# A change to a kernel

A Trainium2 kernel in raw Bass for eight cores. Each change is traced through the code before it is run; then its result is given, and at the end why.

## The inputs

From the reference program:

~~~python
kernel_name = 'mk_prb_d1_jaxref_2048_4272fd'
def setup_inputs(seed: int = 0):
    np.random.seed(seed)
    _w = jnp.asarray
    def _L0_attn_setup():
        import jax, jax.numpy as jnp
        import numpy as np
        HIDDEN = 2048
        HEADS = 16
        HEAD_DIM = HIDDEN // HEADS
        key = jax.random.key(seed)
        ks = jax.random.split(key, 9)
        B, S = (2, 2048)
        x = jax.random.normal(ks[0], (B, S, HIDDEN), dtype=jnp.float32)
        scale = 1.0 / np.sqrt(HIDDEN)
        Wq = jax.random.normal(ks[1], (HIDDEN, HIDDEN), dtype=jnp.float32) * scale
        Wk = jax.random.normal(ks[2], (HIDDEN, HIDDEN), dtype=jnp.float32) * scale
        Wv = jax.random.normal(ks[3], (HIDDEN, HIDDEN), dtype=jnp.float32) * scale
        Wo = jax.random.normal(ks[4], (HIDDEN, HIDDEN), dtype=jnp.float32) * scale
        bq = jnp.zeros((HIDDEN,), dtype=jnp.float32)
        bk = jnp.zeros((HIDDEN,), dtype=jnp.float32)
        bv = jnp.zeros((HIDDEN,), dtype=jnp.float32)
        bo = jnp.zeros((HIDDEN,), dtype=jnp.float32)
        return {'x': x, 'Wq': Wq, 'bq': bq, 'Wk': Wk, 'bk': bk, 'Wv': Wv, 'bv': bv, 'Wo': Wo, 'bo': bo}
    _L0_attn_in = _L0_attn_setup()
    def _L0_ffn_setup():
        import jax, jax.numpy as jnp
        import numpy as np
        TOP_K = 2
        EPS = 1e-06
        key = jax.random.key(seed)
        ks = jax.random.split(key, 5)
        B, S, D, E = (4, 2048, 2048, 8)
        sd = 1.0 / np.sqrt(D)
        return {'x': jax.random.normal(ks[0], (B, S, D), jnp.float32), 'router_w': jax.random.normal(ks[1], (D, E), jnp.float32) * sd, 'router_b': jnp.zeros((E,), jnp.float32), 'expert_w': jax.random.normal(ks[2], (E, D, D), jnp.float32) * sd, 'expert_b': jnp.zeros((E, D), jnp.float32), 'proj_w': jax.random.normal(ks[3], (D, D), jnp.float32) * sd, 'proj_b': jnp.zeros((D,), jnp.float32), 'norm_w': jnp.ones((D,), jnp.float32)}
    _L0_ffn_in = _L0_ffn_setup()
    _d = {
        "L0_attn_x": _L0_attn_in["x"],
        "L0_attn_Wq": _L0_attn_in["Wq"],
        "L0_attn_bq": _L0_attn_in["bq"],
        "L0_attn_Wk": _L0_attn_in["Wk"],
        "L0_attn_bk": _L0_attn_in["bk"],
        "L0_attn_Wv": _L0_attn_in["Wv"],
        "L0_attn_bv": _L0_attn_in["bv"],
        "L0_attn_Wo": _L0_attn_in["Wo"],
        "L0_attn_bo": _L0_attn_in["bo"],
        "L0_ffn_router_w": _L0_ffn_in["router_w"],
        "L0_ffn_router_b": _L0_ffn_in["router_b"],
        "L0_ffn_expert_w": _L0_ffn_in["expert_w"],
        "L0_ffn_expert_b": _L0_ffn_in["expert_b"],
        "L0_ffn_proj_w": _L0_ffn_in["proj_w"],
        "L0_ffn_proj_b": _L0_ffn_in["proj_b"],
        "L0_ffn_norm_w": _L0_ffn_in["norm_w"],
    }
    _x0 = _d["L0_attn_x"]
    _d["L0_attn_x"] = jax.random.normal(jax.random.fold_in(jax.random.key(seed), 1), (8, 2048, 2048), dtype=_x0.dtype)
    del _x0
    return _d
~~~

## The kernel

This version passes the check below. Parts that the changes do not touch are left out, as marked.

~~~python
import numpy as np
import ml_dtypes
from contextlib import ExitStack
import concourse.bass as bass
import concourse.mybir as mybir
from concourse.bass_utils import run_bass_kernel_spmd
F32 = mybir.dt.float32
BF16 = mybir.dt.bfloat16
I32 = mybir.dt.int32
AF = mybir.ActivationFunctionType
ALU = mybir.AluOpType
AX = mybir.AxisListType
PE = mybir.EngineType.PE
NEG = -1e30
S, D, NH, E, HD = 2048, 2048, 16, 8, 128
NT = S // 128
ND = D // 128
NC4 = D // 512
QSCALE = 1.0 / float(np.sqrt(HD))
EPS_LN, EPS_RMS = 1e-5, 1e-6
NS = (2 * S + E * 127) // 128
NV = NC4 * NT
NG = NV + 2 * NH * NC4
def qk_group(n):
    m = n - NV
    chunk, r = divmod(m, 16)
    return NC4 + chunk, r // 4, r % 4, chunk % 2
def by_vector(n):
    return n < NT or (n >= NV and n % 2 == 0)
def evicted(n):
    return sum(1 for m in range(n + 1) if by_vector(m) == by_vector(n))
EVICTED = [evicted(n) for n in range(NG)]
XG_AFTER = {NV + 1 + 3 * s: s for s in range(NS)}
NSTEP = NH * NT
PHASES = NC4
MOE_MM = ND + 1
WINDOWS = (70.0, 135.0, 135.0, 135.0, 40.0)
def step_weight(i):
    return 1.2 + 0.28 * (i + 1)
def phase_steps():
    total = sum(step_weight(g % NT) for g in range(NSTEP))
    own = (total - sum(WINDOWS)) / PHASES
    bounds = []
    for ph in range(PHASES):
        at = sum(WINDOWS[:ph + 1]) + ph * own
        bounds += [at, at + own]
    marks, acc, g = [], 0.0, 0
    for at in bounds:
        while acc < at:
            acc += step_weight(g % NT)
            g += 1
        marks.append(g)
    return [(marks[2 * ph], marks[2 * ph + 1]) for ph in range(PHASES)]
def moe_schedule():
    out = [[[], [], []] for _ in range(NSTEP + 4)]
    for ph, (lo, hi) in enumerate(phase_steps()):
        total, places, done = NS * MOE_MM, 3 * (hi - lo), 0
        for n in range(places):
            upto = total * (n + 1) // places
            for u in range(done, upto):
                out[lo + n // 3][n % 3].append((ph * NS + u // MOE_MM, u % MOE_MM))
            done = upto
        assert done == total
    return out
MOE = moe_schedule()
NM = PHASES * NS
FIN = [[[m for m, j in part if j == MOE_MM - 1] for part in step] for step in MOE]
BEGUN, DONE = {}, {}
# ... lines 69 to 75 left out
def tgroups(g):
    return 1 if g % NT < 8 else 2
UBASE = [sum(tgroups(x) for x in range(g)) for g in range(NSTEP + 1)]
def longs(g):
    return sum(1 for x in range(g) if tgroups(x) == 2)
def build_program():
    nc = bass.Bass("TRN2", target_bir_lowering=False)
    def ext(name, shape, dt=F32):
        return nc.dram_tensor(name, shape, dt, kind="ExternalInput").ap()
    def internal(name, shape, dt):
        return nc.dram_tensor(name, shape, dt, kind="Internal").ap()
    dx = ext("x", [S, D])
    dwv = ext("wv", [NC4, 128, ND * 512])
    dwqk = ext("wqk", [2 * NC4, 128, ND * 512])
    dew = ext("ew", [NC4 * ND, 128, E * 512])
    dwo = ext("wo", [8, 128, 2 * D])
    dpw = ext("pw", [8, 128, 2 * D])
    dcols = ext("cols", [128, 3 * NH])
    dbo, dpb, dnw = ext("bo", [1, D]), ext("pb", [1, D]), ext("nw", [1, D])
    drw = ext("rw", [128, ND * E])
    drb = ext("rb", [1, E])
    deb = ext("eb", [E, D])
    dcb = ext("cb", [128, 512], BF16)
    dcf = ext("cf", [128, 200])
    dout = nc.dram_tensor("out", [S, D], F32, kind="ExternalOutput").ap()
# ... lines 101 to 104 left out
    dpo = internal("po", [16, 128, 2 * D], BF16)
    dy = internal("y", [NS * 128, D], BF16)
    dcat = internal("cat", [NH, 128, S], BF16)
    es = ExitStack()
    def sb(name, shape, dt, where=es, **kw):
        return where.enter_context(nc.sbuf_tensor(name, shape, dt, **kw))
    def ps(name, shape, dt, where):
        return where.enter_context(nc.psum_tensor(name, shape, dt))
# ... lines 113 to 119 left out
    epsr = sb("epsr", [128, 1], F32)
    wt1 = sb("wt1", [128, NT], F32)
    wt2 = sb("wt2", [128, NT], F32)
    sl1 = sb("sl1", [128, NT], I32)
    sl2 = sb("sl2", [128, NT], I32)
    idx = sb("idx", [128, NS], I32)
    eoff = sb("eoff", [128, 40], I32)
    oht = sb("oht", [128, 40], BF16)
    nmax = sb("nmax", [128, 4], F32)
    nsec = sb("nsec", [128, 2], F32)
    rsum = sb("rsum", [128, 4], F32)
    cor = sb("cor", [128, 2], F32)
    den2 = sb("den2", [128, 2], F32)
# ... lines 133 to 140 left out
    xt = [sb(f"xt{i}", [128, D], F32, es_x, side="right") for i in range(4)]
    xn = [sb(f"xn{i}", [128, D], BF16, es_x, side="right") for i in range(3)]
# ... lines 143 to 147 left out
    s_rb = sb("s_rb", [128, E], F32, es_x, side="right")
    def rt(name, n, dt=F32):
        return sb("r_" + name, [128, n], dt, es_x, side="right")
    lg, eq, cc, oh1, oh2, l2, pos = (rt(n, 128) for n in ("lg", "eq", "cc", "oh1", "oh2", "l2", "pos"))
    mx1, mx2, rr, dd, ex, den = (rt(n, NT) for n in ("mx1", "mx2", "rr", "dd", "ex", "den"))
    msel = rt("msel", 128, BF16)
    tot, acc, cmp1, cmp2 = rt("tot", 128), rt("acc", 136), rt("cmp1", 128), rt("cmp2", 320)
    te, bse, bs128, eot, eof = rt("te", 8), rt("bse", 9), rt("bs128", 8), rt("eot", 40), rt("eof", 40)
    sf1, sf2 = rt("sf1", NT), rt("sf2", NT)
    ge, hf1, hf2, rf1, rf2 = rt("ge", NT * 40), rt("hf1", NT), rt("hf2", NT), rt("rf1", NT), rt("rf2", NT)
    lo = rt("lo", 40)
    es_s = ExitStack()
    wr = [sb(f"wr{i}", [128, ND * 512], BF16, es_s) for i in range(3)]
    gst = [sb(f"gst{i}", [128, 512], BF16, es_s) for i in range(4)]
# ... lines 162 to 165 left out
    psR = ps("psR", [128, 512], F32, es_p)
    psG = [ps(f"psG{i}", [128, 512], F32, es_p) for i in range(5)]
    es_p.close()
    es_s.close()
    es_x.close()
    es_w = ExitStack()
    W = [sb(f"W{j}", [128, E * 512], BF16, es_w, side="right") for j in range(ND)]
    es_a = ExitStack()
    qt, kt, vt = [], [], []
    for i in range(2):
        for held, name in ((qt, "qt"), (kt, "kt"), (vt, "vt")):
            held.append(sb(f"{name}{i}", [128, S], BF16, es_a))
    pr = [sb(f"pr{i}", [128, S], BF16, es_a) for i in range(3)]
    pt = [sb(f"pt{i}", [128, ND * 256], BF16, es_a) for i in range(2)]
# ... lines 180 to 182 left out
    ebs = [sb(f"ebs{i}", [128, 512], BF16, es_a) for i in range(2)]
# ... lines 184 to 186 left out
    psP = ps("psP", [128, 1024], BF16, es_q)
    psO = ps("psO", [128, 512], F32, es_q)
    psM = [ps(f"psM{i}", [128, 512], F32, es_q) for i in range(2)]
    es_q.close()
    es_a.close()
    es_e = ExitStack()
    yb = [sb(f"yb{i}", [128, D], F32, es_e) for i in range(2)]
    cat = sb("cat_s", [128, NH * 256], BF16, es_e)
    cT = sb("cT", [128, D], BF16, es_e)
    xb = [sb(f"xb{i}", [128, D], F32, es_e) for i in range(2)]
    nwb = sb("nwb", [128, D], BF16, es_e)
    pbb = sb("pbb", [128, D], BF16, es_e)
    y1 = sb("y1", [128, D], BF16, es_e)
    y2 = sb("y2", [128, D], BF16, es_e)
    tmp = sb("tmp", [128, D], F32, es_e)
    comb = sb("comb", [128, D], BF16, es_e)
# ... lines 203 to 208 left out
    def sem(name):
        return es.enter_context(nc.semaphore(name))
    d_cb, d_c, d_rw = sem("d_cb"), sem("d_c"), sem("d_rw")
    d_w0 = [sem(f"d_w0{i}") for i in range(4)]
    d_x = [sem(f"d_x{i}") for i in range(4)]
    d_wr = [sem(f"d_wr{i}") for i in range(3)]
    d_xgr = [sem(f"d_xgr{i}") for i in range(4)]
    d_po, d_pw, d_wo = sem("d_po"), sem("d_pw"), sem("d_wo")
    d_W = [sem(f"d_W{j}") for j in range(ND)]
    d_q = [sem(f"d_q{i}") for i in range(2)]
    d_k = [sem(f"d_k{i}") for i in range(2)]
    d_v = [sem(f"d_v{i}") for i in range(2)]
    d_xgt = [sem(f"d_xgt{i}") for i in range(3)]
    d_eb = [sem(f"d_eb{i}") for i in range(2)]
    d_y, d_nw, d_pb, d_bo = sem("d_y"), sem("d_nw"), sem("d_pb"), sem("d_bo")
    d_yb = [sem(f"d_yb{i}") for i in range(2)]
    d_xb = [sem(f"d_xb{i}") for i in range(2)]
    d_cat = sem("d_cat")
    s_xn = [sem(f"s_xn{i}") for i in range(3)]
    s_g = [sem(f"s_g{i}") for i in range(4)]
    s_xg = [sem(f"s_xg{i}") for i in range(2)]
    s_y = [sem(f"s_y{i}") for i in range(3)]
    s_ot = [sem(f"s_ot{i}") for i in range(2)]
    s_out = [sem(f"s_out{i}") for i in range(2)]
    p_xT, p_rt, p_g = sem("p_xT"), sem("p_rt"), sem("p_g")
    p_rank, p_tok, p_xg = sem("p_rank"), sem("p_tok"), sem("p_xg")
    p_s, p_t, p_pv, p_moe, p_w = sem("p_s"), sem("p_t"), sem("p_pv"), sem("p_moe"), sem("p_w")
    p_c, p_prj, p_o = sem("p_c"), sem("p_prj"), sem("p_o")
    v_ms, v_bn, v_bmu, v_xT, v_dd = sem("v_ms"), sem("v_bn"), sem("v_bmu"), sem("v_xT"), sem("v_dd")
    v_sel, v_oh, v_idx, v_eo, v_g, v_xg = (sem("v_sel"), sem("v_oh"), sem("v_idx"), sem("v_eo"), sem("v_g"),
                                           sem("v_xg"))
    v_max, v_sc, v_pt, v_y = sem("v_max"), sem("v_sc"), sem("v_pt"), sem("v_y")
    v_comb, v_c, v_prj, v_ssq, v_z, v_out = (sem("v_comb"), sem("v_c"), sem("v_prj"), sem("v_ssq"), sem("v_z"),
# ... lines 242 to 247 left out
    def g_sem(n):
        return v_g if by_vector(n) else a_g
    def xnT8(jg, t):
        return xnT.ap().rearrange("p (j t) -> p j t", j=ND)[:, jg * 8:(jg + 1) * 8, t * 128:(t + 1) * 128]
    def three(ap, n):
        return ap.rearrange("p (a b) -> p a b", b=n)
    def pw_rows(j, c):
        return W[j // 2][:, (j % 2) * D + c * 512:(j % 2) * D + (c + 1) * 512]
    def wo_rows(j, c):
        return W[8 + j // 2][:, (j % 2) * D + c * 512:(j % 2) * D + (c + 1) * 512]
    def sync_program(q):
        q.dma_start(out=xt[0][:], in_=dx[0:128, :]).then_inc(d_x[0], 16)
        q.dma_start(out=cb[:], in_=dcb).then_inc(d_cb, 16)
        q.dma_start(out=xt[1][:], in_=dx[128:256, :]).then_inc(d_x[1], 16)
        q.dma_start(out=xt[2][:], in_=dx[256:384, :]).then_inc(d_x[2], 16)
        q.dma_start(out=cf[:], in_=dcf).then_inc(d_c, 16)
# ... lines 264 to 267 left out
        def group_store(n):
            q.wait_ge(g_sem(n), EVICTED[n])
            if n < NV:
                c, t = divmod(n, NT)
                to = dv[t * 128:(t + 1) * 128, c * 512:(c + 1) * 512]
            else:
                chunk, hl, nk, key = qk_group(n)
                h = (chunk - NC4) // 2 * 4 + hl
                to = dqk[key * NH + h, :, nk * 512:(nk + 1) * 512]
            q.dma_start(out=to, in_=gst[n % 4][:]).then_inc(s_g[n % 4], 16)
        def head_load(h):
            b = h % 2
            q.dma_start(out=qt[b][:], in_=dqk[h]).then_inc(d_q[b], 16)
            q.dma_start(out=kt[b][:], in_=dqk[NH + h]).then_inc(d_k[b], 16)
            q.dma_start(out=three(vt[b].ap(), 128),
                        in_=dv[:, h * 128:(h + 1) * 128].rearrange("(t p) d -> p t d", p=128)
                        ).then_inc(d_v[b], 16)
# ... lines 285 to 307 left out
        for r in range(2):
            q.wait_ge(s_xg[r], 16 * ((NS + 1 - r) // 2))
        def xg_load(m):
            q.dma_start(out=xgt[m % 3][:], in_=dxg[m % NS]).then_inc(d_xgt[m % 3], 16)
        def y_store(m):
            s, c = m % NS, m // NS
            q.wait_ge(v_y, m + 1)
            q.dma_start(out=dy[s * 128:(s + 1) * 128, c * 512:(c + 1) * 512], in_=ys[m % 3][:]
                        ).then_inc(s_y[m % 3], 16)
        for m in range(3):
            xg_load(m)
        for g in range(NSTEP):
            for part in FIN[g]:
                for m in part:
                    if m + 3 < NM:
                        q.wait_ge(p_moe, m + 1)
                        xg_load(m + 3)
                    if m:
                        y_store(m - 1)
            if g % NT == 4 and 1 <= g // NT < NH - 1:
                h = g // NT + 1
                q.wait_ge(p_s, UBASE[(h - 1) * NT])
                q.wait_ge(p_pv, (h - 1) * 8)
                head_load(h)
            if g == DONE[NM - 1][0]:
                y_store(NM - 1)
                q.wait_ge(d_po, 16 * 16)
                for j in range(ND):
                    q.wait_ge(p_w, PHASES * ND - ND + j + 1)
                    q.dma_start(out=W[j][:], in_=dpo[j]).then_inc(d_pw if j < 8 else d_wo, 16)
        def cat_load(b):
            q.dma_start(out=three(cat.ap(), 256),
                        in_=dcat[:, :, b * 256:(b + 1) * 256].rearrange("h d t -> d h t")).then_inc(d_cat, 16)
        def x_load(t):
            q.dma_start(out=xb[t % 2][:], in_=dx[t * 128:(t + 1) * 128, :]).then_inc(d_xb[t % 2], 16)
        q.wait_ge(s_ot[0], 16 * NH * 4)
        q.wait_ge(s_ot[1], 16 * NH * 4)
        cat_load(0)
        x_load(0)
        x_load(1)
        for t in range(NT):
            if t % 2 and t + 1 < NT:
                q.wait_ge(p_o, (t + 1) * NC4)
                cat_load((t + 1) // 2)
# ... lines 352 to 358 left out
    def pool_program(q):
        def weights(n):
            if n >= 3:
                q.wait_ge(p_g, 16 * (n - 2))
            of = dwv[n] if n < NC4 else dwqk[n - NC4]
            q.dma_start(out=wr[n % 3][:], in_=of, max_dma_last_dim=2048).then_inc(d_wr[n % 3], 16)
        def experts(k):
            q.dma_start(out=W[k % ND][:], in_=dew[k], max_dma_last_dim=2048).then_inc(d_W[k % ND], 16)
        def gather(s):
            if s >= 4:
                q.wait_ge(p_xg, 2 * (s - 3))
            q.indirect_dma_start(out=xgr[s % 4][:], out_offset=None, in_=dxn[:, :],
                                 in_offset=bass.IndirectOffsetOnAxis(ap=idx[:, s:s + 1], axis=0)
                                 ).then_inc(d_xgr[s % 4], 16)
        q.dma_start(out=s_rw[:], in_=drw).then_inc(d_rw, 16)
# ... lines 374 to 387 left out
        q.wait_ge(v_eo, 1)
        for k in range(8):
            for s in range(5 * k, min(5 * k + 5, NS)):
                gather(s)
            if 6 + k < 12:
                weights(6 + k)
            experts(8 + k)
        q.wait_ge(p_g, NG)
        for j in range(8):
            experts(j)
        for r in range(4):
            q.wait_ge(s_g[r], 16 * NG // 4)
        for r in range(2):
            q.wait_ge(s_xg[r], 16 * ((NS + 1 - r) // 2))
        for b in range(2):
            q.memset(ebs[b][:], 0.0)
        q.drain()
        for c in range(NC4):
            if c >= 2:
                q.wait_ge(p_moe, (c - 1) * NS)
            q.dma_start(out=ebs[c % 2][0:E, :], in_=deb[:, c * 512:(c + 1) * 512]).then_inc(d_eb[c % 2], 16)
            if c:
                for j in range(ND):
                    q.wait_ge(p_w, (c - 1) * ND + j + 1)
                    experts(c * ND + j)
            for k in range(4 * c, 4 * c + 4):
                q.wait_ge(p_moe, c * NS + 2 + 8 * (k % 4))
                q.dma_start(out=dpo[k], in_=dpw[k] if k < 8 else dwo[k - 8], max_dma_last_dim=2048).then_inc(d_po, 16)
        for r in range(3):
            q.wait_ge(s_y[r], 16 * ((NM + 2 - r) // 3))
        def rows(t):
            for y, sl in ((y1, sl1), (y2, sl2)):
                q.indirect_dma_start(out=y[:], out_offset=None, in_=dy[:, :],
                                     in_offset=bass.IndirectOffsetOnAxis(ap=sl[:, t:t + 1], axis=0)
                                     ).then_inc(d_y, 16)
        def residual(t):
            q.dma_start(out=yb[t % 2][:], in_=dxn[t * 128:(t + 1) * 128, :]).then_inc(d_yb[t % 2], 16)
        def with_bias(t):
            q.wait_ge(d_yb[t % 2], 16 * (t // 2 + 1))
            q.tensor_tensor(yb[t % 2][:], yb[t % 2][:], pbb[:], ALU.add).then_inc(g_y0, 1)
        def input_bias(t):
            q.wait_ge(d_xb[t % 2], 16 * (t // 2 + 1))
            q.tensor_tensor(xb[t % 2][:], xb[t % 2][:], bob[:], ALU.add)
        rows(0)
        q.wait_ge(a_o, NSTEP // 2)
        residual(0)
        q.wait_ge(s_ot[0], 16 * NH * 4)
        q.wait_ge(s_ot[1], 16 * NH * 4)
        q.dma_start(out=pbb[:], in_=dpb.partition_broadcast(128)).then_inc(d_pb, 16)
        residual(1)
# ... lines 438 to 445 left out
        for t in range(NT):
# ... lines 447 to 452 left out
            q.drain()
            q.tensor_tensor(xb[t % 2][:], xb[t % 2][:], yb[t % 2][:], ALU.add).then_inc(g_zx, 1)
            q.drain()
            if t + 2 < NT:
# ... lines 457 to 459 left out
    def pe_program(q):
        q.wait_ge(d_cb, 16)
        def transpose8(to, of, jg):
            for u in range(8):
                j = jg * 8 + u
                mm = q.transpose(to[:, u * 128:(u + 1) * 128], of[:, j * 128:(j + 1) * 128], ident)
            return mm
        def xn_transposes(t):
            q.wait_ge(a_xn, t + 1)
            for jg in range(2):
                if t:
                    q.wait_ge(v_xT if jg == 0 else a_xT, t)
                transpose8(psT[jg], xn[t % 3], jg).then_inc(p_xT, 1)
        def wait_chunk(c):
            q.wait_ge(d_wr[c % 3], 16 * (c // 3 + (c % 3 > 0)))
        def begin_group(n):
            if n >= 5:
                q.wait_ge(g_sem(n - 5), EVICTED[n - 5])
        def v_group(n):
            c, t = divmod(n, NT)
            begin_group(n)
            for j in range(ND):
                if n == 0 and j % 4 == 0:
                    q.wait_ge(d_w0[j // 4], 16)
                mm = q.matmul(psG[n % 5][:, :], xnT[:, j * S + t * 128:j * S + (t + 1) * 128],
                              wr[c % 3][:, j * 512:(j + 1) * 512], start=j == 0, stop=j == ND - 1)
            mm.then_inc(p_g, 1)
        xn_transposes(0)
        q.wait_ge(d_rw, 16)
        for t in range(NT):
# ... lines 490 to 493 left out
            for j in range(ND):
                mm = q.matmul(psR[:, t * E:(t + 1) * E], xnT[:, j * S + t * 128:j * S + (t + 1) * 128],
                              s_rw[:, j * E:(j + 1) * E], start=j == 0, stop=j == ND - 1)
            mm.then_inc(p_rt, 1)
            v_group(t)
        for c in range(1, NC4):
            wait_chunk(c)
            for t in range(NT):
# ... lines 502 to 506 left out
                if c == 1 and t == 14:
                    q.wait_ge(v_oh, 1)
                    for k in range(2):
                        for u in range(NT):
                            mm = q.matmul(psR[:, 384:464], xt[k][:, u * 128:(u + 1) * 128],
                                          xt[2 + k][:, u * 80:(u + 1) * 80], start=k + u == 0,
                                          stop=k == 1 and u == NT - 1)
                    mm.then_inc(p_tok, 1)
        for n in range(NV, NG):
            chunk, hl, nk, key = qk_group(n)
# ... lines 517 to 519 left out
            for j in range(ND):
                mm = q.matmul(psG[n % 5][:, :], wr[chunk % 3][:, j * 512 + hl * 128:j * 512 + (hl + 1) * 128],
                              xnT[:, j * S + nk * 512:j * S + (nk + 1) * 512],
                              start=j == 0, stop=j == ND - 1)
            mm.then_inc(p_g, 1)
            if n in XG_AFTER:
                s = XG_AFTER[n]
                q.wait_ge(d_xgr[s % 4], 16 * (s // 4 + 1))
                for jg in range(2):
                    if s:
                        q.wait_ge(v_xg if jg == 0 else a_xg, s)
                    transpose8(psT[jg], xgr[s % 4], jg).then_inc(p_xg, 1)
        q.wait_ge(v_g, sum(1 for n in range(NG) if by_vector(n)))
        q.wait_ge(a_g, sum(1 for n in range(NG) if not by_vector(n)))
        q.wait_ge(v_xg, NS)
        q.wait_ge(a_xg, NS)
        q.wait_ge(v_eo, 1)
        place = {}
        def load_expert(m):
            place[m] = nc.values_load(eoff[0:1, m % NS:m % NS + 1], engines=[PE], min_val=0,
                                      max_val=(E - 1) * 512,
                                      skip_runtime_bounds_check_because="seven is the largest expert kept")
        def moe(units):
            for m, j in units:
                ph, s = divmod(m, NS)
                if j == 0:
                    if m == 0:
                        load_expert(0)
                    if m + 1 < NM:
                        load_expert(m + 1)
                    if m >= 2:
                        q.wait_ge(v_y, m - 1)
                    q.wait_ge(d_xgt[m % 3], 16 * (m // 3 + 1))
                    place[m, "x2"] = q.lower_val(place[m] * 2)
                if s == 0 and j < ND:
                    q.wait_ge(d_W[j], 16 * (ph + 1))
                if j == ND:
                    if s == 0:
                        q.wait_ge(d_eb[ph % 2], 16 * (ph // 2 + 1))
                    q.matmul(psM[m % 2][:, :], oht[:, s:s + 1].to_broadcast([128, 128]), ebs[ph % 2][:],
                             start=False, stop=True).then_inc(p_moe, 1)
                    for reg in (q.lower_val(place[m]), place.pop((m, "x2"))):
                        nc.free_register(reg)
                    place.pop(m)
                    continue
                mm = q.matmul(psM[m % 2][:, :], xgt[m % 3][:, j * 128:(j + 1) * 128],
                              W[j][:, bass.ds(place[m], 512)], start=j == 0, stop=False)
                if s == NS - 1:
                    mm.then_inc(p_w, 1)
                reg = place[m, "x2"]
                nc.free_register(reg.__class__(name=mm.ins.ins[0].regref, engine=PE))
        def scores(g, half):
            h, i = divmod(g, NT)
            u = UBASE[g] + half
            o = u % 2 * 1024
            if u >= 2:
                q.wait_ge(a_exp, u - 1)
            if i == 0:
                q.wait_ge(d_q[h % 2], 16 * (h // 2 + 1))
                q.wait_ge(d_k[h % 2], 16 * (h // 2 + 1))
            row = qt[h % 2][:, i * 128:(i + 1) * 128]
            end = min(i + 1, 8 * half + 8)
            diagonal = end == i + 1
            for k in range(8 * half, end, 4):
                n = min(4, end - k) * 128
                to = o + (k - 8 * half) * 128
                mm = q.matmul(psS[:, to:to + n], row, kt[h % 2][:, k * 128:k * 128 + n], start=True,
                              stop=k + 4 < end or not diagonal)
            if diagonal:
                to = o + (i - 8 * half) * 128
                mm = q.matmul(psS[:, to:to + 128], ident, cmask, start=False, stop=True)
            mm.then_inc(p_s, 1)
        def probs(g, k):
            i = g % NT
            if k == 0:
                q.wait_ge(v_sc, g + 1)
                if g:
                    q.wait_ge(a_pt, g)
            else:
                q.wait_ge(v_pt, longs(g + 1))
            for u in range(min(8, i + 1 - 8 * k)):
                mm = q.transpose(psP[:, u * 128:(u + 1) * 128],
                                 pr[g % 3][:, (8 * k + u) * 128:(8 * k + u + 1) * 128], ident)
            mm.then_inc(p_t, 1)
        def values(k):
            h, a = divmod(k, 8)
# ... lines 606 to 617 left out
            q.matmul(psO[:, 128:256], vt[h % 2][:, last * 128:(last + 1) * 128],
                     pt[k % 2][:, last * 256 + 128:(last + 1) * 256], start=False, stop=True).then_inc(p_pv, 1)
        for g in range(NSTEP + 3):
            if g < NSTEP:
# ... lines 622 to 633 left out
        q.wait_ge(a_o, NSTEP // 2)
        q.wait_ge(v_y, NM)
        def comb_transposes(t):
            q.wait_ge(v_comb, t + 1)
            for jg in range(2):
                if t:
                    q.wait_ge(v_c if jg == 0 else a_c, t)
                transpose8(psC[jg], comb, jg).then_inc(p_c, 1)
        def begin_projection(n):
            if n >= 6:
                t, c = divmod(n - 6, 2 * NC4)
                if c < NC4:
                    q.wait_ge(v_prj, t * NC4 + c + 1)
                else:
                    q.wait_ge(v_out, t * NC4 + c - NC4 + 1)
        comb_transposes(0)
        q.wait_ge(d_pw, 16 * 8)
        for t in range(NT):
            q.wait_ge(v_c, t + 1)
            q.wait_ge(a_c, t + 1)
            for c in range(NC4):
                n = t * 2 * NC4 + c
                begin_projection(n)
                for j in range(ND):
                    mm = q.matmul(psE[n % 6][:, :], cT[:, j * 128:(j + 1) * 128], pw_rows(j, c),
                                  start=j == 0, stop=j == ND - 1)
                mm.then_inc(p_prj, 1)
            if t == 0:
                q.wait_ge(d_wo, 16 * 8)
            if t % 2 == 0:
                q.wait_ge(d_cat, 16 * (t // 2 + 1))
            for c in range(NC4):
                n = t * 2 * NC4 + NC4 + c
# ... lines 667 to 669 left out
                for j in range(ND):
                    mm = q.matmul(psE[n % 6][:, :], cat[:, j * 256 + (t % 2) * 128:j * 256 + (t % 2 + 1) * 128],
                                  wo_rows(j, c), start=j == 0, stop=j == ND - 1)
                mm.then_inc(p_o, 1)
    def vector_program(q):
        q.memset(epsc[:], EPS_LN).then_inc(v_ms, 1)
        q.memset(epsr[:], EPS_RMS).then_inc(v_ms, 1)
        def xT_out(t):
            q.wait_ge(p_xT, 2 * t + 1)
            q.tensor_copy(xnT8(0, t), three(psT[0].ap(), 128)).then_inc(v_xT, 1)
        def v_first(n):
            q.wait_ge(p_g, n + 1)
            if n >= 4:
                q.wait_ge(s_g[n % 4], 16 * (n // 4))
            q.tensor_copy(gst[n % 4][:], psG[n % 5][:, :]).then_inc(v_g, 1)
        def stats(t):
            q.wait_ge(d_x[t % 4], 16 * (t // 4 + 1))
            for c in range(4):
                q.bn_stats(bst[:, t % 2 * 24 + c * 6:t % 2 * 24 + (c + 1) * 6], xt[t % 4][:, c * 512:(c + 1) * 512])
            q.drain()
            q.bn_aggr(mv[:, 2 * (t % 2):2 * (t % 2) + 2], bst[:, t % 2 * 24:t % 2 * 24 + 24]).then_inc(v_bn, 1)
# ... lines 691 to 709 left out
        v_first(NT - 1)
        def wide(ap):
            return ap.unsqueeze(2).to_broadcast([128, NT, E])
        def across(ap):
            return ap.unsqueeze(1).to_broadcast([128, NT, E])
        def pick(of, mx, oh):
            q.tensor_reduce(mx[:], three(of[:], E), AX.X, ALU.max)
            q.drain()
            q.tensor_tensor(three(eq[:], E), three(of[:], E), wide(mx[:]), ALU.is_equal)
            q.drain()
            q.tensor_tensor(three(cc[:], E), three(eq[:], E), across(c_w8), ALU.mult)
            q.drain()
            q.tensor_reduce(rr[:], three(cc[:], E), AX.X, ALU.max)
            q.drain()
            q.tensor_tensor(three(oh[:], E), three(cc[:], E), wide(rr[:]), ALU.is_equal)
            q.drain()
# ... lines 726 to 731 left out
        pick(l2, mx2, oh2)
        q.tensor_tensor(msel[:], oh1[:], oh2[:], ALU.add).then_inc(v_sel, 1)
        q.tensor_tensor(dd[:], mx2[:], mx1[:], ALU.subtract).then_inc(v_dd, 1)
        q.memset(acc[:, 0:E], 0.0)
# ... lines 736 to 790 left out
                                ALU.is_equal, ALU.mult)
        q.drain().then_inc(v_oh, 1)
        q.tensor_reduce(eot[:], three(cmp2[:], E), AX.X, ALU.add)
        q.drain()
        q.tensor_scalar_min(eot[:], eot[:], float(E - 1))
        q.drain()
        q.tensor_scalar_mul(eof[:], eot[:], 512.0)
        q.tensor_scalar(oht[:], eot[:], c_p, None, ALU.is_equal)
        q.drain()
        q.tensor_copy(eoff[:], eof[:])
        q.drain().then_inc(v_eo, 1)
        q.wait_ge(p_tok, 1)
        q.tensor_copy(lo[:], psR[:, 384:424])
# ... lines 804 to 827 left out
        def row_max(g, half):
            i, b = g % NT, g % 2
            u = UBASE[g] + half
            o, n = u % 2 * 1024, (min(i + 1, 8 * half + 8) - 8 * half) * 128
            q.wait_ge(p_s, u + 1)
            if half == 0:
                q.tensor_reduce(nmax[:, 2 * b:2 * b + 1], psS[:, o:o + n], AX.X, ALU.max, negate=True
# ... lines 835 to 840 left out
        def scale(g):
            i, b = g % NT, g % 2
            q.wait_ge(a_exp, UBASE[g + 1])
            if tgroups(g) == 1:
                q.reciprocal(rrec[:, 2 * b:2 * b + 1], rsum[:, 2 * b:2 * b + 1])
# ... lines 846 to 860 left out
        def products(tiles):
            for m in tiles:
                q.wait_ge(a_th, m + 1)
                if m >= 3:
                    q.wait_ge(s_y[m % 3], 16 * (m // 3))
                q.scalar_tensor_tensor(ys[m % 3][:], th[m % 2][:], 1.0, psM[m % 2][:, :], ALU.add, ALU.mult
                                       ).then_inc(v_y, 1)
        def probs_out(g):
            k, r = divmod(g, 2)
            q.wait_ge(p_t, UBASE[g] + 1)
            if k >= 2 and r == 0:
                q.wait_ge(p_pv, k - 1)
            q.tensor_copy(three(pt[k % 2].ap(), 256)[:, 0:8, r * 128:(r + 1) * 128], three(psP.ap(), 128)
                          ).then_inc(v_pt, 1)
        def combine(t):
            q.wait_ge(a_tmp, t + 1)
            q.wait_ge(d_y, 32 * (t + 1))
            if t:
                q.wait_ge(p_c, 2 * t)
            q.scalar_tensor_tensor(comb[:], y2[:], wt2[:, t:t + 1], tmp[:], ALU.mult, ALU.add).then_inc(v_comb, 1)
        for g in range(NSTEP + 2):
            if g < NSTEP:
# ... lines 883 to 895 left out
        def cT_out(t):
            q.wait_ge(p_c, 2 * t + 1)
            if t:
                q.wait_ge(p_prj, t * NC4)
            q.tensor_copy(cT[:, 0:1024], psC[0][:]).then_inc(v_c, 1)
        def projected(t, c):
            q.wait_ge(p_prj, t * NC4 + c + 1)
            q.tensor_tensor(yb[t % 2][:, c * 512:(c + 1) * 512], yb[t % 2][:, c * 512:(c + 1) * 512],
                            psE[(t * 2 * NC4 + c) % 6][:, :], ALU.add).then_inc(v_prj, 1)
        def row_stats(t, c):
            q.bn_stats(est[:, c * 6:(c + 1) * 6], yb[t % 2][:, c * 512:(c + 1) * 512])
        def mean_square(t):
            b = t % 2
            q.bn_aggr(emv[:, 2 * b:2 * b + 2], est[:])
            q.drain()
            q.scalar_tensor_tensor(msq[:, b:b + 1], emv[:, 2 * b:2 * b + 1], emv[:, 2 * b:2 * b + 1],
                                   emv[:, 2 * b + 1:2 * b + 2], ALU.mult, ALU.add).then_inc(v_ssq, 1)
        def normed(t):
            b = t % 2
            q.wait_ge(a_rstd, t + 1)
            q.scalar_tensor_tensor(yb[b][:], yb[b][:], rstd[:, b:b + 1], nwb[:], ALU.mult, ALU.mult
                                   ).then_inc(v_z, 1)
        cT_out(0)
        for t in range(NT):
# ... lines 920 to 934 left out
            for c in range(NC4):
                q.wait_ge(p_o, t * NC4 + c + 1)
                q.tensor_tensor(xb[t % 2][:, c * 512:(c + 1) * 512], xb[t % 2][:, c * 512:(c + 1) * 512],
                                psE[(t * 2 * NC4 + NC4 + c) % 6][:, :], ALU.add).then_inc(v_out, 1)
    def scalar_program(q):
        def xT_out(t):
            q.wait_ge(p_xT, 2 * t + 2)
            q.copy(xnT8(1, t), three(psT[1].ap(), 128)).then_inc(a_xT, 1)
        def v_out(n):
            q.wait_ge(p_g, n + 1)
            if n >= 4:
                q.wait_ge(s_g[n % 4], 16 * (n // 4))
            q.copy(gst[n % 4][:], psG[n % 5][:, :]).then_inc(a_g, 1)
        def deviation(t):
            b = t % 2
            q.wait_ge(v_bn, t + 1)
            q.activation(lnv[:, b:b + 1], mv[:, 2 * b + 1:2 * b + 2], AF.Ln, bias=epsc[:])
            q.drain()
            q.activation(rsig[:, b:b + 1], lnv[:, b:b + 1], AF.Exp, scale=-0.5).then_inc(a_rs, 1)
# ... lines 954 to 972 left out
        for n in range(NT, NG):
            if n < NV:
                v_out(n)
            elif not by_vector(n):
# ... lines 977 to 981 left out
                q.activation(gst[n % 4][:], psG[n % 5][:, :], AF.Identity, bias=bias,
                             scale=1.0 if key else QSCALE).then_inc(a_g, 1)
            if n in XG_AFTER:
                s = XG_AFTER[n]
# ... lines 986 to 989 left out
        def tanhs(tiles):
            for m in tiles:
                q.wait_ge(p_moe, m + 1)
                if m >= 2:
                    q.wait_ge(v_y, m - 1)
                q.activation(th[m % 2][:], psM[m % 2][:, :], AF.Tanh, scale=0.5).then_inc(a_th, 1)
        def exps(g, half):
# ... lines 997 to 1003 left out
            elif g >= 3:
                q.wait_ge(p_t, UBASE[g - 2])
            q.activation(pr[g % 3][:, lo:hi], psS[:, o:o + hi - lo], AF.Exp,
                         bias=nmax[:, 2 * b + half:2 * b + half + 1],
                         accum_out=rsum[:, 2 * b + half:2 * b + half + 1]).then_inc(a_exp, 1)
        def probs_out(g):
            k, r = divmod(g, 2)
            if g == 0:
                for n in range(4):
                    q.wait_ge(s_g[n], 16 * NG // 4)
                for n in range(2):
                    q.wait_ge(s_xg[n], 16 * ((NS + 1 - n) // 2))
            lo, hi = 8 * (tgroups(g) - 1), g % NT + 1
            q.wait_ge(p_t, UBASE[g + 1])
            if k >= 2 and r == 0:
                q.wait_ge(p_pv, k - 1)
            q.copy(three(pt[k % 2].ap(), 256)[:, lo:hi, r * 128:(r + 1) * 128],
                   three(psP[:, 0:(hi - lo) * 128], 128)).then_inc(a_pt, 1)
        def scaled(t):
            q.wait_ge(d_y, 32 * (t + 1))
            if t:
                q.wait_ge(v_comb, t)
            q.activation(tmp[:], y1[:], AF.Copy, scale=wt1[:, t:t + 1]).then_inc(a_tmp, 1)
        for g in range(NSTEP + 4):
# ... lines 1028 to 1041 left out
            if g >= 5 and g % 2 == 1:
                k = (g - 5) // 2
                h, a = divmod(k, 8)
                q.wait_ge(a_o, k + 1)
                q.dma_start(out=dcat[h, :, a * 256:(a + 1) * 256], in_=ot[k % 2][:]).then_inc(s_ot[k % 2], 16)
            if 4 <= g < NSTEP + 4 and g % 2 == 0:
                k = (g - 4) // 2
                h = k // 8
                q.wait_ge(p_pv, k + 1)
                if k >= 2:
                    q.wait_ge(s_ot[k % 2], 16 * (k // 2))
                q.activation(ot[k % 2][:], psO[:, 0:256], AF.Identity, bias=cols[:, 2 * NH + h:2 * NH + h + 1]
                             ).then_inc(a_o, 1)
        def cT_out(t):
            q.wait_ge(p_c, 2 * t + 2)
            if t:
                q.wait_ge(p_prj, t * NC4)
            q.copy(cT[:, 1024:2048], psC[1][:]).then_inc(a_c, 1)
# ... lines 1060 to 1079 left out
def _consts():
    p = np.arange(128)
    cb = np.zeros((128, 512), np.float32)
    cb[:, 0:128] = np.eye(128)
    cb[:, 128:256] = np.where(p[None, :] > p[:, None], NEG, 0.0)
    cb[:, 256:384] = p[:, None] < p[None, :]
    cb[:, 384:512] = 1.0
    cf = np.zeros((128, 200), np.float32)
    cf[:, 0:8] = 8 - np.arange(8)
    cf[:, 8:24] = 128 * np.arange(16)
    cf[:, 24:64] = np.arange(40)
    cf[:, 64] = p
    cf[:, 72:200] = p
    return cb.astype(ml_dtypes.bfloat16), cf
def _chunks(w):
    return np.ascontiguousarray(w.reshape(ND, 128, NC4, 512).transpose(2, 1, 0, 3)).reshape(NC4, 128, ND * 512)
def make_weights(W):
    cb, cf = _consts()
    q, k = _chunks(W["Wq"].T), _chunks(W["Wk"].T)
    ew = W["ew"].reshape(E, ND, 128, NC4, 512).transpose(3, 1, 2, 0, 4)
    def rows(w):
        return np.ascontiguousarray(w.reshape(8, 2, 128, D).transpose(0, 2, 1, 3)).reshape(8, 128, 2 * D)
    return {
        "wv": _chunks(W["Wv"].T),
        "wqk": np.ascontiguousarray(np.stack([q, k], axis=1)).reshape(2 * NC4, 128, ND * 512),
        "ew": np.ascontiguousarray(ew).reshape(NC4 * ND, 128, E * 512),
        "wo": rows(W["Wo"].T),
        "pw": rows(W["pw"]),
        "cols": np.ascontiguousarray(np.concatenate(
            [W[n].reshape(NH, 128).T for n in ("bq", "bk", "bv")], axis=1)),
        "bo": W["bo"].reshape(1, -1), "pb": W["pb"].reshape(1, -1), "nw": W["nw"].reshape(1, -1),
        "rw": np.ascontiguousarray(W["rw"].reshape(ND, 128, E).transpose(1, 0, 2)).reshape(128, ND * E),
        "rb": W["rb"].reshape(1, -1),
        "eb": W["eb"],
        "cb": cb, "cf": cf,
    }
def kernel(L0_attn_x, L0_attn_Wq, L0_attn_bq, L0_attn_Wk, L0_attn_bk,
# ... lines 1117 to 1120 left out
    W = dict(
# ... lines 1122 to 1131 left out
        ew=np.ascontiguousarray(L0_ffn_expert_w, np.float32),
# ... lines 1133 to 1146 left out
~~~

## The check

Each version is built for the chip and then run in the instruction-level simulator with its race detector on. The run must end, and the outputs must be finite and agree with the reference within bounds. A version can fail by a data race, a semaphore race, a deadlock, NaN or inf, wrong values, a read of memory that it has not written, or a refusal by the build. The simulator fills memory that was never written with NaN and refuses most reads of bytes that still belong to an earlier tile.

## Change 1, to the kernel above

~~~diff
--- before.py
+++ after.py
@@ -34,7 +34,11 @@
 NSTEP = NH * NT
 PHASES = NC4
 MOE_MM = ND + 1
-WINDOWS = (70.0, 135.0, 135.0, 135.0, 40.0)
+LAST = [min((e + 1) * NT, (2 * S + 127 * (e + 1)) // 128) for e in range(E)]
+LATE = E - 1
+NQ = ND // 4
+PIECES = (5, 4, 3, 4)
+WINDOWS = (66.0, 80.0, 80.0, 80.0, 40.0)
 def step_weight(i):
     return 1.2 + 0.28 * (i + 1)
 def phase_steps():
@@ -87,7 +91,7 @@
     dx = ext("x", [S, D])
     dwv = ext("wv", [NC4, 128, ND * 512])
     dwqk = ext("wqk", [2 * NC4, 128, ND * 512])
-    dew = ext("ew", [NC4 * ND, 128, E * 512])
+    dew = ext("ew", [NC4 * NQ, 128, E * 2048])
     dwo = ext("wo", [8, 128, 2 * D])
     dpw = ext("pw", [8, 128, 2 * D])
     dcols = ext("cols", [128, 3 * NH])
@@ -123,7 +127,7 @@
     sl1 = sb("sl1", [128, NT], I32)
     sl2 = sb("sl2", [128, NT], I32)
     idx = sb("idx", [128, NS], I32)
-    eoff = sb("eoff", [128, 40], I32)
+    eoff = sb("eoff", [128, 160], I32)
     oht = sb("oht", [128, 40], BF16)
     nmax = sb("nmax", [128, 4], F32)
     nsec = sb("nsec", [128, 2], F32)
@@ -152,7 +156,7 @@
     mx1, mx2, rr, dd, ex, den = (rt(n, NT) for n in ("mx1", "mx2", "rr", "dd", "ex", "den"))
     msel = rt("msel", 128, BF16)
     tot, acc, cmp1, cmp2 = rt("tot", 128), rt("acc", 136), rt("cmp1", 128), rt("cmp2", 320)
-    te, bse, bs128, eot, eof = rt("te", 8), rt("bse", 9), rt("bs128", 8), rt("eot", 40), rt("eof", 40)
+    te, bse, bs128, eot, eof = rt("te", 8), rt("bse", 9), rt("bs128", 8), rt("eot", 40), rt("eof", 160)
     sf1, sf2 = rt("sf1", NT), rt("sf2", NT)
     ge, hf1, hf2, rf1, rf2 = rt("ge", NT * 40), rt("hf1", NT), rt("hf2", NT), rt("rf1", NT), rt("rf2", NT)
     lo = rt("lo", 40)
@@ -169,7 +173,7 @@
     es_s.close()
     es_x.close()
     es_w = ExitStack()
-    W = [sb(f"W{j}", [128, E * 512], BF16, es_w, side="right") for j in range(ND)]
+    W = [sb(f"W{g}", [128, E * 2048], BF16, es_w, side="right") for g in range(NQ - 1, -1, -1)][::-1]
     es_a = ExitStack()
     qt, kt, vt = [], [], []
     for i in range(2):
@@ -190,8 +194,8 @@
     es_q.close()
     es_a.close()
     es_e = ExitStack()
+    cat = sb("cat_s", [128, NH * 256], BF16, es_e)
     yb = [sb(f"yb{i}", [128, D], F32, es_e) for i in range(2)]
-    cat = sb("cat_s", [128, NH * 256], BF16, es_e)
     cT = sb("cT", [128, D], BF16, es_e)
     xb = [sb(f"xb{i}", [128, D], F32, es_e) for i in range(2)]
     nwb = sb("nwb", [128, D], BF16, es_e)
@@ -214,7 +218,8 @@
     d_wr = [sem(f"d_wr{i}") for i in range(3)]
     d_xgr = [sem(f"d_xgr{i}") for i in range(4)]
     d_po, d_pw, d_wo = sem("d_po"), sem("d_pw"), sem("d_wo")
-    d_W = [sem(f"d_W{j}") for j in range(ND)]
+    d_W = [sem(f"d_W{g}") for g in range(NQ)]
+    d_late = sem("d_late")
     d_q = [sem(f"d_q{i}") for i in range(2)]
     d_k = [sem(f"d_k{i}") for i in range(2)]
     d_v = [sem(f"d_v{i}") for i in range(2)]
@@ -232,7 +237,7 @@
     s_out = [sem(f"s_out{i}") for i in range(2)]
     p_xT, p_rt, p_g = sem("p_xT"), sem("p_rt"), sem("p_g")
     p_rank, p_tok, p_xg = sem("p_rank"), sem("p_tok"), sem("p_xg")
-    p_s, p_t, p_pv, p_moe, p_w = sem("p_s"), sem("p_t"), sem("p_pv"), sem("p_moe"), sem("p_w")
+    p_s, p_t, p_pv, p_moe = sem("p_s"), sem("p_t"), sem("p_pv"), sem("p_moe")
     p_c, p_prj, p_o = sem("p_c"), sem("p_prj"), sem("p_o")
     v_ms, v_bn, v_bmu, v_xT, v_dd = sem("v_ms"), sem("v_bn"), sem("v_bmu"), sem("v_xT"), sem("v_dd")
     v_sel, v_oh, v_idx, v_eo, v_g, v_xg = (sem("v_sel"), sem("v_oh"), sem("v_idx"), sem("v_eo"), sem("v_g"),
@@ -252,9 +257,9 @@
     def three(ap, n):
         return ap.rearrange("p (a b) -> p a b", b=n)
     def pw_rows(j, c):
-        return W[j // 2][:, (j % 2) * D + c * 512:(j % 2) * D + (c + 1) * 512]
+        return W[j // 8][:, j % 8 * D + c * 512:j % 8 * D + (c + 1) * 512]
     def wo_rows(j, c):
-        return W[8 + j // 2][:, (j % 2) * D + c * 512:(j % 2) * D + (c + 1) * 512]
+        return W[2 + j // 8][:, j % 8 * D + c * 512:j % 8 * D + (c + 1) * 512]
     def sync_program(q):
         q.dma_start(out=xt[0][:], in_=dx[0:128, :]).then_inc(d_x[0], 16)
         q.dma_start(out=cb[:], in_=dcb).then_inc(d_cb, 16)
@@ -314,6 +319,9 @@
             q.wait_ge(v_y, m + 1)
             q.dma_start(out=dy[s * 128:(s + 1) * 128, c * 512:(c + 1) * 512], in_=ys[m % 3][:]
                         ).then_inc(s_y[m % 3], 16)
+        def cat_load(b):
+            q.dma_start(out=three(cat.ap(), 256),
+                        in_=dcat[:, :, b * 256:(b + 1) * 256].rearrange("h d t -> d h t")).then_inc(d_cat, 16)
         for m in range(3):
             xg_load(m)
         for g in range(NSTEP):
@@ -331,18 +339,20 @@
                 head_load(h)
             if g == DONE[NM - 1][0]:
                 y_store(NM - 1)
+                q.wait_ge(p_s, UBASE[(NH - 1) * NT])
+                q.wait_ge(p_pv, (NH - 1) * 8)
+                q.wait_ge(s_ot[0], 16 * ((NH - 1) * 4 + 1))
+                cat_load(0)
                 q.wait_ge(d_po, 16 * 16)
+                q.wait_ge(p_moe, NM)
                 for j in range(ND):
-                    q.wait_ge(p_w, PHASES * ND - ND + j + 1)
-                    q.dma_start(out=W[j][:], in_=dpo[j]).then_inc(d_pw if j < 8 else d_wo, 16)
-        def cat_load(b):
-            q.dma_start(out=three(cat.ap(), 256),
-                        in_=dcat[:, :, b * 256:(b + 1) * 256].rearrange("h d t -> d h t")).then_inc(d_cat, 16)
+                    if j == 5:
+                        q.wait_ge(d_y, 32)
+                    q.dma_start(out=W[j // 4][:, j % 4 * 4096:(j % 4 + 1) * 4096], in_=dpo[j]).then_inc(d_pw if j < 8 else d_wo, 16)
         def x_load(t):
             q.dma_start(out=xb[t % 2][:], in_=dx[t * 128:(t + 1) * 128, :]).then_inc(d_xb[t % 2], 16)
         q.wait_ge(s_ot[0], 16 * NH * 4)
         q.wait_ge(s_ot[1], 16 * NH * 4)
-        cat_load(0)
         x_load(0)
         x_load(1)
         for t in range(NT):
@@ -362,8 +372,9 @@
                 q.wait_ge(p_g, 16 * (n - 2))
             of = dwv[n] if n < NC4 else dwqk[n - NC4]
             q.dma_start(out=wr[n % 3][:], in_=of, max_dma_last_dim=2048).then_inc(d_wr[n % 3], 16)
-        def experts(k):
-            q.dma_start(out=W[k % ND][:], in_=dew[k], max_dma_last_dim=2048).then_inc(d_W[k % ND], 16)
+        def experts(c, g, lo, hi, to):
+            q.dma_start(out=W[g][:, lo * 2048:hi * 2048], in_=dew[c * NQ + g, :, lo * 2048:hi * 2048],
+                        max_dma_last_dim=2048).then_inc(to, 16)
         def gather(s):
             if s >= 4:
                 q.wait_ge(p_xg, 2 * (s - 3))
@@ -391,10 +402,13 @@
                 gather(s)
             if 6 + k < 12:
                 weights(6 + k)
-            experts(8 + k)
+            experts(0, k // 4, k % 4 * 2, k % 4 * 2 + 2, d_W[k // 4])
         q.wait_ge(p_g, NG)
-        for j in range(8):
-            experts(j)
+        for g in (2, 3):
+            experts(0, g, 0, 4, d_W[g])
+            experts(0, g, 4, LATE, d_W[g])
+        for g in (2, 3):
+            experts(0, g, LATE, E, d_late)
         for r in range(4):
             q.wait_ge(s_g[r], 16 * NG // 4)
         for r in range(2):
@@ -402,17 +416,32 @@
         for b in range(2):
             q.memset(ebs[b][:], 0.0)
         q.drain()
+        def bias_rows(c):
+            q.dma_start(out=ebs[c % 2][0:E, :], in_=deb[:, c * 512:(c + 1) * 512]).then_inc(d_eb[c % 2], 16)
+        bias_rows(0)
+        bias_rows(1)
+        done = 0
         for c in range(NC4):
-            if c >= 2:
-                q.wait_ge(p_moe, (c - 1) * NS)
-            q.dma_start(out=ebs[c % 2][0:E, :], in_=deb[:, c * 512:(c + 1) * 512]).then_inc(d_eb[c % 2], 16)
             if c:
-                for j in range(ND):
-                    q.wait_ge(p_w, (c - 1) * ND + j + 1)
-                    experts(c * ND + j)
-            for k in range(4 * c, 4 * c + 4):
-                q.wait_ge(p_moe, c * NS + 2 + 8 * (k % 4))
-                q.dma_start(out=dpo[k], in_=dpw[k] if k < 8 else dwo[k - 8], max_dma_last_dim=2048).then_inc(d_po, 16)
+                q.wait_ge(p_moe, c * NS)
+                if c + 1 < NC4:
+                    bias_rows(c + 1)
+                for g in range(NQ):
+                    q.wait_ge(p_moe, c * NS + 2 * g)
+                    experts(c, g, LATE, E, d_late)
+            for k in range(PIECES[c]):
+                q.wait_ge(p_moe, c * NS + (8 if c else 2) + 2 * k)
+                q.dma_start(out=dpo[done], in_=dpw[done] if done < 8 else dwo[done - 8], max_dma_last_dim=2048
+                            ).then_inc(d_po, 16)
+                done += 1
+            if c + 1 < NC4:
+                for g in range(NQ):
+                    q.wait_ge(p_moe, c * NS + LAST[0] + 4 * g)
+                    experts(c + 1, g, 0, 1, d_W[g])
+                for e in range(1, LATE):
+                    q.wait_ge(p_moe, c * NS + LAST[e])
+                    for g in range(NQ):
+                        experts(c + 1, g, e, e + 1, d_W[g])
         for r in range(3):
             q.wait_ge(s_y[r], 16 * ((NM + 2 - r) // 3))
         def rows(t):
@@ -536,9 +565,11 @@
         q.wait_ge(v_eo, 1)
         place = {}
         def load_expert(m):
-            place[m] = nc.values_load(eoff[0:1, m % NS:m % NS + 1], engines=[PE], min_val=0,
-                                      max_val=(E - 1) * 512,
-                                      skip_runtime_bounds_check_because="seven is the largest expert kept")
+            for r in range(4):
+                at = 40 * r + m % NS
+                place[m, r] = nc.values_load(eoff[0:1, at:at + 1], engines=[PE], min_val=512 * r,
+                                             max_val=LATE * 2048 + 512 * r,
+                                             skip_runtime_bounds_check_because="seven is the largest expert kept")
         def moe(units):
             for m, j in units:
                 ph, s = divmod(m, NS)
@@ -550,23 +581,25 @@
                     if m >= 2:
                         q.wait_ge(v_y, m - 1)
                     q.wait_ge(d_xgt[m % 3], 16 * (m // 3 + 1))
-                    place[m, "x2"] = q.lower_val(place[m] * 2)
-                if s == 0 and j < ND:
-                    q.wait_ge(d_W[j], 16 * (ph + 1))
+                    for r in range(4):
+                        place[m, r, "x2"] = q.lower_val(place[m, r] * 2)
+                if s == 0 and j < ND and j % 4 == 0:
+                    q.wait_ge(d_W[j // 4], 16 * ((4 if j < 8 else 2) + LATE * ph))
+                if s == NT and j == 0:
+                    q.wait_ge(d_late, 16 * (2 + NQ * ph))
                 if j == ND:
                     if s == 0:
                         q.wait_ge(d_eb[ph % 2], 16 * (ph // 2 + 1))
                     q.matmul(psM[m % 2][:, :], oht[:, s:s + 1].to_broadcast([128, 128]), ebs[ph % 2][:],
                              start=False, stop=True).then_inc(p_moe, 1)
-                    for reg in (q.lower_val(place[m]), place.pop((m, "x2"))):
-                        nc.free_register(reg)
-                    place.pop(m)
+                    for r in range(4):
+                        for reg in (q.lower_val(place[m, r]), place.pop((m, r, "x2"))):
+                            nc.free_register(reg)
+                        place.pop((m, r))
                     continue
                 mm = q.matmul(psM[m % 2][:, :], xgt[m % 3][:, j * 128:(j + 1) * 128],
-                              W[j][:, bass.ds(place[m], 512)], start=j == 0, stop=False)
-                if s == NS - 1:
-                    mm.then_inc(p_w, 1)
-                reg = place[m, "x2"]
+                              W[j // 4][:, bass.ds(place[m, j % 4], 512)], start=j == 0, stop=False)
+                reg = place[m, 0, "x2"]
                 nc.free_register(reg.__class__(name=mm.ins.ins[0].regref, engine=PE))
         def scores(g, half):
             h, i = divmod(g, NT)
@@ -794,7 +827,8 @@
         q.drain()
         q.tensor_scalar_min(eot[:], eot[:], float(E - 1))
         q.drain()
-        q.tensor_scalar_mul(eof[:], eot[:], 512.0)
+        for r in range(4):
+            q.tensor_scalar(eof[:, 40 * r:40 * r + 40], eot[:], 2048.0, 512.0 * r, ALU.mult, ALU.add)
         q.tensor_scalar(oht[:], eot[:], c_p, None, ALU.is_equal)
         q.drain()
         q.tensor_copy(eoff[:], eof[:])
@@ -1096,13 +1130,13 @@
 def make_weights(W):
     cb, cf = _consts()
     q, k = _chunks(W["Wq"].T), _chunks(W["Wk"].T)
-    ew = W["ew"].reshape(E, ND, 128, NC4, 512).transpose(3, 1, 2, 0, 4)
+    ew = W["ew"].reshape(E, NQ, 4, 128, NC4, 512).transpose(4, 1, 3, 0, 2, 5)
     def rows(w):
         return np.ascontiguousarray(w.reshape(8, 2, 128, D).transpose(0, 2, 1, 3)).reshape(8, 128, 2 * D)
     return {
         "wv": _chunks(W["Wv"].T),
         "wqk": np.ascontiguousarray(np.stack([q, k], axis=1)).reshape(2 * NC4, 128, ND * 512),
-        "ew": np.ascontiguousarray(ew).reshape(NC4 * ND, 128, E * 512),
+        "ew": np.ascontiguousarray(ew).reshape(NC4 * NQ, 128, E * 2048),
         "wo": rows(W["Wo"].T),
         "pw": rows(W["pw"]),
         "cols": np.ascontiguousarray(np.concatenate(
~~~

### Trace

1. Hunks in order.
 - Constants: `LAST`, `LATE`=7, `NQ`=4, `PIECES`, shorter `WINDOWS` (moves MoE units in `MOE`).
 - `dew` becomes [16, 128, 16384].
 - `eoff` and `eof` go to 160 columns.
 - `W` becomes four tiles of 16384 BF16 columns, allocated 3, 2, 1, 0 from the right.
 - `cat` moves ahead of `yb` in `es_e`.
 - `d_W` has four semaphores, `d_late` is new, `p_w` is removed.
 - `pw_rows` and `wo_rows` are re-indexed.
 - Sync: `cat_load(0)` is earlier, `dpo` goes into quarters of `W`, and there is a `d_y` wait at j=5.
 - Pool: `experts` loads expert ranges; bias rows, pieces and prefetches are reordered.
 - PE: four registers per tile, new waits.
 - Vector: `eof` is built for four r. Host: the `ew` layout.

2. `LAST`. S=2048 and top-2, so an expert holds at most 2048 tokens, 16 tiles. e=0: min(16, 4223//128=32)=16. e=1: min(32, 33)=32. e=2..6: 34, 35, 36, 37, 38. e=7: 39=NS. Is LAST[e] a true bound on the tile after the last of expert e? The assigned tokens total 4096 and each expert wastes at most 127, so the first e+1 experts use at most (4096+127(e+1))//128 tiles. Spare tiles are clamped by `tensor_scalar_min(eot, E-1)` to expert 7, never to an early one. The bound holds.

3. Layout. `reshape(E, NQ, 4, 128, NC4, 512).transpose(4, 1, 3, 0, 2, 5)` gives [c, g, p, e, r, col]. The column in `W[g]` is e*2048+r*512. `eof` has 2048*e+512*r in column 40r+s, and the matmul takes `W[j // 4][:, bass.ds(place[m, j % 4], 512)]`. With j=4g+r the contraction rows are 128j+p, matching `xgt` column j*128. Largest offset 7*2048+1536=15872, plus 512 is 16384: inside the tile. The columns read for s=38, r=3 are 158<160. The four `tensor_scalar` writes precede the drain before `tensor_copy(eoff, eof)`, and `eot` was drained earlier. The operands are fp32 in SBUF with fp32 immediates, legal on VectorE.

4. First `W` loads. k=0..7 issue `experts(0, k // 4, ...)`, four 8 KiB pieces (two experts each) per tile: `d_W[0]` and `d_W[1]` reach 64. After `p_g` NG, g=2,3 get ranges 0:4 and 4:7: 32 each; then 7:8 on `d_late`, 32 in total. PE waits for 16*(4 or 2) at phase 0 and `d_late` 32 at s=16. For g=0,1 expert 7 is inside the k loop. Can expert 7 be needed before s=16? The other seven hold at least 2048 tokens, so at least 16 tiles precede it. Every byte is loaded before use.

5. Placement. Reverse allocation puts `W[2]`, `W[3]` in the top 64 KiB (old `W0..W7`) and `W[0]`, `W[1]` below (old `W8..W15`). Inside the lower half the order is reversed: k=0 now writes the lowest 8 KiB, which `W15` reached at k=7. Does anything there still live? Buffers of `es_s` printed here (`wr`, `gst`) live until the last groups, and old `W15` was issued before `wait_ge(p_g, NG)`, so they would have conflicted already. The right-side routing scratch could lie there. The pool issues gathers 0..4 first; these need `idx`, and gather 4 waits `p_xg` 2. The tail of the vector routing (804 to 827) and the pool waits (374 to 387) are left out, so a remaining scratch use is not decided. This stays a residual risk.

6. Later loads. Phase c=0: pieces wait `p_moe` 2, 4, ..., 10. Then expert 0 for phase 1 waits 16, 20, 24, 28 for g=0..3; e=1 at 32, e=6 at 38. Per g that is 7 increments of 16, so phase 1 expects 16*(4+7)=176 or 16*(2+7)=144; `16 * ((4 if j < 8 else 2) + LATE * ph)` gives these. Expert 7 for phase 1 waits `p_moe` 39+2g, four DMAs on `d_late`: 32+64=96=16*(2+4). Phase 3: 16*(4+21)=400 and 16*(2+12)=224. All agree.

7. Can these waits be met by the wrong increments? Phase c+1's `d_W` DMAs start after `p_moe` c*NS+16, which is after PE passed the phase-c wait; each wait asks for the whole total. `d_late` for c follows `p_moe` c*NS, after the wait at s=16 of phase c-1. No partial sum from a later batch can help.

8. Does a load overwrite weights still being read? `p_moe` rises on the last matmul of a tile, and the Trainium skill states that MATMULs start and complete in program order. Expert e is overwritten only after LAST[e] tiles. Expert 7 is overwritten only after the whole preceding phase. PE reads other columns of the same tile meanwhile; the offsets differ, and step 2 bounds them. An order by values alone is enough only where accesses are judged by actual bytes.

9. Deadlock on the pool queue. Phase c waits reach c*NS+6 for late loads, then pieces at most c*NS+14, then 16..38. PE reaches s=16 before needing `d_late`, and needs phase c+1 weights only after 39. Every wait is below what PE can reach. `PIECES` sums to 16, so `d_po` gets 256.

10. Bias rows. `bias_rows(0)` and `(1)` follow the memsets and `q.drain()`. Row 2 goes into `ebs[0]` after `p_moe` 39, row 3 into `ebs[1]` after 78: their readers are phases 0 and 1. PE's waits 16, 16, 32, 32 match.

11. Projection weights. Removed: `p_w` waits; the replacement is `wait_ge(p_moe, NM)`, after all matmuls on `W`. Piece k lands at `W[k // 4]`, column k%4*4096. For row j, k=j//2: column (j%8)*2048 in `W[j // 8]`, as `pw_rows` reads. For wo, k=8+j//2 gives `W[2 + j // 8]`. Correct.

12. `cat_load(0)` early. `cat` is 16*256*2=8 KiB at the start of `es_e`, exactly `qt0` and `kt0`. Their last readers are scores of head 14; `p_s` UBASE[240] covers them, and heads 15 use index 1. The source is columns 0:256 of every head, stored as k=8h on `s_ot[0]`; k=120 is the 61st such store, and `16 * ((NH - 1) * 4 + 1)` is 976=16*61. A later store cannot fill in, since `ot` reuse at k waits `s_ot` 16*(k//2). `yb` now covers `vt0`, `qt1`, `kt1`, `vt1`; `residual` waits `a_o` 128, after all `values`. The tiles after them keep their addresses, since 8+16 KiB equals 16+8.

13. Does the sync queue block there? The last `head_load` is at g=228; the final tile ends about 40 of weight before the end, near g=247. `y_store(NM - 1)` is issued before, so the pool's `s_y` waits clear and `rows(0)` raises `d_y` to 32 with no need of W[1]. The next `rows` must follow `combine(0)`, itself after `d_y` 32. No cycle.

14. Registers on PE: 4 for m, 4 for m+1, 4 doubled, one per matmul, all freed at j=ND. About 13 instead of four; the Trainium skill does not state a limit. The doubled values are released per r. Space: `eoff` and `eof` each add 480 bytes; the total cannot be formed from printed lines.

15. Weighing: counts, bounds, addresses and queue order agree. The riskiest new access is the prefetch into `W[g]` while PE reads it, closed by `q.wait_ge(p_moe, c * NS + LAST[e])`. What remains is the reversed first-load order against left-out scratch lifetimes, and register or space limits. The forecast is that the version passes.

Verdict before the run: it passes the check (chance of passing: 77 in 100).

### Result

The version passed the check.

## Why change 1 passed

A near version read memory that it had not written, or went out of bounds:

~~~text
RuntimeError: Attempt to read data for sbuf tensor W0 (id: 89) accessed memory that's potentially conflicting with
  - W (line 114, 
~~~

From that version to this one (the hunks that bear on the fault; 7 others are left out):

~~~diff
--- before.py
+++ after.py
@@ -174,12 +174,5 @@
     es_x.close()
     es_w = ExitStack()
-    W = []
-    for j in range(ND):
-        at, size = (j // 4) * 4 * E * 512 + (j % 4) * 512, (4 * LATE + 1) * 512
-        with ExitStack() as es_j:
-            if at + size < ND * E * 512:
-                sb(f"beyond{j}", [128, ND * E * 512 - at - size], BF16, es_j, side="right")
-            W.append(sb(f"W{j}", [128, size], BF16, es_j, side="right"))
-    Wall = sb("W", [128, ND * E * 512], BF16, es_w, side="right")
+    W = [sb(f"W{g}", [128, E * 2048], BF16, es_w, side="right") for g in range(NQ - 1, -1, -1)][::-1]
     es_a = ExitStack()
     qt, kt, vt = [], [], []
@@ -381,6 +374,5 @@
             q.dma_start(out=wr[n % 3][:], in_=of, max_dma_last_dim=2048).then_inc(d_wr[n % 3], 16)
         def experts(c, g, lo, hi, to):
-            at = g * 4 * E * 512
-            q.dma_start(out=Wall[:, at + lo * 2048:at + hi * 2048], in_=dew[c * NQ + g, :, lo * 2048:hi * 2048],
+            q.dma_start(out=W[g][:, lo * 2048:hi * 2048], in_=dew[c * NQ + g, :, lo * 2048:hi * 2048],
                         max_dma_last_dim=2048).then_inc(to, 16)
         def gather(s):
@@ -598,11 +593,12 @@
                     q.matmul(psM[m % 2][:, :], oht[:, s:s + 1].to_broadcast([128, 128]), ebs[ph % 2][:],
                              start=False, stop=True).then_inc(p_moe, 1)
-                    for reg in (q.lower_val(place[m]), place.pop((m, "x2"))):
-                        nc.free_register(reg)
-                    place.pop(m)
+                    for r in range(4):
+                        for reg in (q.lower_val(place[m, r]), place.pop((m, r, "x2"))):
+                            nc.free_register(reg)
+                        place.pop((m, r))
                     continue
                 mm = q.matmul(psM[m % 2][:, :], xgt[m % 3][:, j * 128:(j + 1) * 128],
-                              W[j][:, bass.ds(place[m], 512)], start=j == 0, stop=False)
-                reg = place[m, "x2"]
+                              W[j // 4][:, bass.ds(place[m, j % 4], 512)], start=j == 0, stop=False)
+                reg = place[m, 0, "x2"]
                 nc.free_register(reg.__class__(name=mm.ins.ins[0].regref, engine=PE))
         def scores(g, half):
~~~

The place most easily broken is who owns the expert weights' bytes when PE reads them. Here `experts` writes `W[g][:, lo * 2048:hi * 2048]`, the matmul reads `W[j // 4][:, bass.ds(place[m, j % 4], 512)]`, and the projections are loaded and read through the same four tiles, all allocated in `es_w`.

The near version wrote through `Wall` (tensor name "W") and read through sixteen `W{j}`. Each of those was allocated in `es_j`, closed at once, and then covered by `Wall`. Its `W0` started at column 0 and was 14848 columns wide, `(4 * LATE + 1) * 512`; the others were shifted by (j % 4) * 512 inside their quarter, so that one register per tile could serve all j. By the allocation order the addresses appear right, but the bytes belonged to "W". The message names exactly this pair: a read for `W0` conflicting with `W`.

The deciding rule is the check's: most reads of bytes that still belong to another tensor are refused, and here the loads through `Wall` had written them. This version drops the aliases and moves the shift into the offset, with `eof` holding 2048*e + 512*r and four registers per tile. The highest slice ends at 15872 + 512 = 16384, the tile's edge. The prefetches wait on `p_moe`: expert 0 for `c * NS + LAST[0] + 4 * g`, experts 1 to 6 for `c * NS + LAST[e]`, and expert 7 until the preceding phase has ended. Whether the aliases would give right values on a chip is not run.

The trace in hindsight. The forecast was right. Steps 3, 4 and 11 decided it: writer, reader and offsets all use the same `W[g]`. The trace did not, however, name ownership under one name as the risk, and chose the prefetch instead. One clause of step 14 is false: the register made for each matmul is freed right after that matmul, and at j=ND only the eight registers of tile m are freed; the count of about 13 stands. Recounted: `LAST` 16, 32, 34 to 39; `d_W` 176, 144 and 400; `d_late` 96 and 224; `s_ot[0]` 976.

In this check the pass settles step 5's doubt about scratch lifetimes, step 8's about DMA writes beside register-offset reads in one tile, and step 14's about registers and space. Steps 5 and 13 leaned on left-out lines: the routing tail, and where the later `rows` are issued.

To carry over. When a change re-cuts a buffer into overlapping or re-allocated tensors, check that each read goes through the tensor that owns the bytes and was written; put a finer shift into the index rather than into an alias.
